# A change to a kernel

A Trainium2 kernel in raw Bass. Each change is traced through the code before it is run; then its result is given, and at the end why.

## The inputs

From the reference program:

~~~python
kernel_name = 'mk_adj_ffn_d2_adj_r2_7a9acd'
~~~

The reference program's inputs, by name, type and shape:

~~~text
x: float32 [64, 128, 128]
adj: float32 [64, 128, 128]
nodemask: float32 [64, 128]
L0_gnn_weight: float32 [128, 128]
L0_gnn_bias: float32 [128]
L0_ffn_router_w: float32 [8, 128]
L0_ffn_w1: float32 [8, 128, 128]
L0_ffn_b1: float32 [8, 128]
L0_ffn_w2: float32 [8, 128, 128]
L0_ffn_b2: float32 [8, 128]
L1_gnn_W: float32 [128, 128]
L1_gnn_b: float32 [128]
L1_gnn_a1: float32 [128]
L1_gnn_a2: float32 [128]
L1_gnn_att_b: float32 []
L1_ffn_Wr: float32 [128, 8]
L1_ffn_br: float32 [8]
L1_ffn_W1: float32 [8, 128, 256]
L1_ffn_b1: float32 [8, 256]
L1_ffn_W2: float32 [8, 256, 128]
L1_ffn_b2: float32 [8, 128]
L1_ffn_gamma: float32 [128]
L1_ffn_beta: float32 [128]
~~~

## The kernel

This version passes the check below. Parts that the changes do not touch are left out, as marked.

~~~python
import concourse.bass as bass
from concourse import mybir
from contextlib import ExitStack
fp32 = mybir.dt.float32
fp16 = mybir.dt.float16
int32 = mybir.dt.int32
ALU = mybir.AluOpType
ACT = mybir.ActivationFunctionType
AX = mybir.AxisListType
class Count:
    def __init__(self, sem, free=0):
        self.sem, self.free = sem, free
    def wait(self, eng, n):
        eng.wait_ge(self.sem, n + self.free)
class Chain:
    def __init__(self, eng, sem, base=0):
        self.eng, self.sem, self.base, self.n = eng, sem, base, 0
    def __call__(self, ins):
        self.n += 1
        ins.then_inc(self.sem, 1)
        self.eng.wait_ge(self.sem, self.base + self.n)
def graph_network(nc, x, adj, nodemask, g0_w, g0_b, f0_router, f0_w1, f0_b1, f0_w2, f0_b2,
                  g1_w, g1_b, g1_a1, g1_a2, g1_attb, f1_wr, f1_br, f1_w1, f1_b1, f1_w2, f1_b2,
                  gamma, beta, out):
    B, N, D = x.shape
    E = f0_router.shape[0]
    F = f1_w1.shape[2]
    HALVES = F // D
    T = 4
    GW = T * N
    G = B // T
    CAPACITY = float(-(-B * N * 5 // (4 * E)))
    EPS = 1e-5
    WS = 64.0
    BIG = -3.0e38
    ctx = ExitStack()
    with ctx:
        def sb(name, shape, dt=fp32):
            return ctx.enter_context(nc.sbuf_tensor(name, shape, dt))
        credits = []
        def count(name, free=0):
            c = Count(ctx.enter_context(nc.semaphore(name)), free)
            if free:
                credits.append(c)
            return c
        def sem(name):
            return ctx.enter_context(nc.semaphore(name))
        X = sb("X", [128, B * D])
# ... lines 49 to 52 left out
        XN = sb("XN", [128, 2, GW])
        ZT = sb("ZT", [128, 2, GW])
        stats = sb("stats", [128, B, 6])
        rstd = sb("rstd", [128, B])
        nmr = sb("nmr", [128, B])
        ln_a = sb("ln_a", [128, B])
        ln_b = sb("ln_b", [128, B])
        ln_c = sb("ln_c", [128, B])
        ident = sb("ident", [128, 128])
        ident16 = sb("ident16", [128, 128], fp16)
        ones = sb("ones", [128, 128])
        selector = sb("selector", [128, E, 128], fp16)
        rank = sb("rank", [128, E])
        two_ones = sb("two_ones", [128, 128], fp16)
        rows_in = sb("rows_in", [128, 128])
        cols = sb("cols", [128, 128])
        g0w = sb("g0w", [128, D])
        g0b = sb("g0b", [128, D])
        g1w = sb("g1w", [128, D])
        g1b = sb("g1b", [128, D])
        avec = sb("avec", [128, 4])
        attb = sb("attb", [128, 1])
# ... lines 75 to 77 left out
        bet = sb("bet", [128, D])
        epst = sb("epst", [128, 1])
        router = sb("router", [128, 2 * E], fp16)
        raw = sb("raw", [128, 2 * E * D + 2 * E * F])
# ... lines 82 to 92 left out
        mb1 = sb("mb1", [128, E * F], fp16)
        mb2 = sb("mb2", [E, D])
        mbt = XTh[0:64, 0:E * F]
        wTh, wTl = sb("wTh", [128, D], fp16), sb("wTl", [128, D], fp16)
        v12 = sb("v12", [128, 2])
        v1h, v1l = sb("v1h", [128, 128], fp16), sb("v1l", [128, 128], fp16)
        v2h, v2l = sb("v2h", [128, 128], fp16), sb("v2l", [128, 128], fp16)
        att_const = sb("att_const", [128, 1])
        lg = [ZT[:, 0, :], sb("gates", [128, B * E]), ZT[:, 1, :], adj_in[:, 3, :]]
        small = [sb(f"small{i}", [128, B]) for i in range(3)]
        cpad = sb("cpad", [128, 2, T, 128], fp16)
        cT = sb("cT", [128, 2, GW], fp16)
        h32 = adj_in
        hc32 = ZT
        hh = sb("hh", [128, 4, GW], fp16)
        hl = sb("hl", [128, 4, GW], fp16)
        def in_raw(k, n=2):
            return raw[:, k * GW:(k + n) * GW].rearrange("p (a c) -> p a c", a=n)
        sig, att = in_raw(0), in_raw(2)
        H = raw[:, 4 * GW:4 * GW + 2 * T * (D + 1)].rearrange("p (a t d) -> p a t d", a=2, t=T)
        g1b_rows = sb("g1b_rows", [128, T, D], fp16)
        mask2 = sb("mask2", [128, B])
        frac = sb("frac", [128, 2, 3 * T])
        xsum = sb("xsum", [128, B])
        r = [sb(f"r{i}", [B, E]) for i in range(6)]
        rc = [sb(f"rc{i}", [B, 1]) for i in range(8)]
        diag = sb("diag", [B, 4, B])
        gate = sb("gate", [128, 4, B])
        index = sb("index", [128, 2 * B], int32)
        mix = sb("mix", [B, 2, E])
        mixT = sb("mixT", [E, 2, B])
        b2sum = sb("b2sum", [128, D], fp16)
# ... lines 125 to 127 left out
        U = hT
        PS = ctx.enter_context(nc.psum_tensor("PS", [128, 8, 512], fp32))
        def bank(i):
            return PS[:, i, :]
        logits = PS[:, 6:8, :].rearrange("p a c -> p (a c)")
        def first_three(t):
            return t[:, 0:(T - 1) * (D + 1)].rearrange("p (t d) -> p t d", t=T - 1)
        def tile(t, b, n=1, w=128):
            return t[:, bass.ds(b * w, n * w)]
        vec = sem("vec_own")
# ... lines 138 to 170 left out
        exp_in = sem("exp_in")
        exp_out = sem("exp_out")
# ... lines 173 to 224 left out
        CG = 4
        CB = CG * T
        CHUNKS = B // CB
# ... lines 228 to 250 left out
        SMALL, BIG_LOADS = 16 * (15 + 1 + 3 + 2), 16 * 4
        @block.gpsimd
        def _(g_):
            own = Chain(g_, pool)
            own(g_.memset(ident[:, :], 0.0))
            own(g_.affine_select(out=ident[:, :], in_=ident[:, :], compare_op=ALU.not_equal, fill=1.0,
                                 base=0, pattern=[[-1, 128]], channel_multiplier=1))
            own(g_.memset(ones[:, :], 1.0))
            own(g_.memset(epst[:, :], EPS))
            own(g_.memset(two_ones[:, :], 0.0))
            own(g_.memset(two_ones[0:1, :], 1.0))
            own(g_.memset(two_ones[32:33, :], 1.0))
            own(g_.memset(b2w[:, :], 0.0))
            own(g_.memset(mb1[:, :], 0.0))
            own(g_.memset(cpad[:, :, :, :], 0.0))
            for e in range(E):
                own(g_.memset(rank[:, e:e + 1], float(E - e)))
            g_.sem_inc(ident_made, 1)
            def add_row(g, row):
                return g_.tensor_tensor(tile(X, g, 1, GW).rearrange("p (t d) -> p t d", t=T),
                                        tile(X, g, 1, GW).rearrange("p (t d) -> p t d", t=T),
                                        row[:, :].unsqueeze(1).broadcast_to([128, T, D]), ALU.add)
            def low(dst, src, high):
                own(g_.tensor_scalar(src, src, WS, None, ALU.mult))
                own(g_.tensor_tensor(dst, src, high, ALU.subtract))
                g_.sem_inc(split_low, 1)
            g_.wait_ge(split_high, 1)
            low(mb1[32:33, :], mb1raw[32:33, :], mbt[32:33, :])
# ... lines 279 to 300 left out
            def attend(g, p):
                sig_ready.wait(g_, g + 1)
                att_used.wait(g_, g - 1)
                g_.tensor_tensor(att[:, p, :], sig[:, p, :], tile(adjT, g, 1, GW), ALU.mult).then_inc(att_ready.sem, 1)
            def residual(g, p):
                u_saved.wait(g_, g + 1)
                g_.tensor_tensor(tile(X, g, 1, GW), U[:, p, :], tile(X, g, 1, GW), ALU.add).then_inc(x3_ready.sem, 1)
# ... lines 308 to 323 left out
            def fetch(g, p):
                n4l_saved.wait(g_, g + 1)
                f_made.wait(g_, (g - 1) * T)
                for dst, src in ((hh, XTh), (hl, XTl)):
                    ins = g_.tensor_copy(dst[:, p, :], tile(src, g, 1, GW))
                ins.then_inc(x_fetched.sem, 1)
# ... lines 330 to 333 left out
        def _(act):
            own = Chain(act, scl)
            def load(dst, src):
                act.dma_start(dst, src).then_inc(weights_loaded, 16)
# ... lines 338 to 364 left out
            def sqrt(k):
                act.wait_ge(moments, k)
                act.activation(ln_a[:, :], ln_c[:, :], ACT.Sqrt, bias=epst[:, :]).then_inc(sqrt_done, 1)
            def norm(dst, g, ready, rows=range(T)):
                for j in rows:
                    ins = act.activation(dst[:, j * D:(j + 1) * D], X[:, bass.ds(g * GW + j * D, D)], ACT.Identity,
                                         bias=nmr[:, bass.ds(g * T + j, 1)], scale=rstd[:, bass.ds(g * T + j, 1)])
                ins.then_inc(ready.sem, 1)
            act.wait_ge(weights_loaded, SMALL)
            act.wait_ge(ident_made, 1)
            own(act.activation(ident16[:, :], ident[:, :], ACT.Copy))
            act.wait_ge(prep_pe, 1)
            own(act.activation(cols[:, 0:B + 2 * E], bank(6)[:, 0:B + 2 * E], ACT.Copy))
            own(act.activation(wTh[:, :], bank(6)[:, 128:256], ACT.Copy, scale=WS))
            own(act.activation(v12[:, :], bank(6)[:, 256:258], ACT.Copy, scale=WS))
            own(act.activation(v1h[:, :], v12[:, 0:1].broadcast_to([128, 128]), ACT.Copy))
            own(act.activation(v2h[:, :], v12[:, 1:2].broadcast_to([128, 128]), ACT.Copy))
            own(act.activation(router[:, 0:E], cols[:, B:B + E], ACT.Copy, scale=WS))
            own(act.activation(att_const[:, :], bank(6)[:, 258:259], ACT.Identity, bias=attb[:, :]))
            act.sem_inc(prep_hi, 1)
            def highs(*pairs):
                for dst, src in pairs:
                    own(act.activation(dst, src, ACT.Copy, scale=WS))
                act.sem_inc(split_high, 1)
            highs((mb1[0:1, :], mb1raw[0:1, :]), (mbt[32:33, :], mb1raw[32:33, :]))
            act.wait_ge(big_loaded, BIG_LOADS)
            highs((w1h[:, :], w1raw), (w2h[:, :], w2raw), (b2w[0:E, :], b2raw[0:E, :]),
                  (b2w[32:32 + E, :], b2raw[32:32 + E, :]), (b2t[64:64 + E, :], b2raw[64:64 + E, :]))
            sqrt(1)
            act.wait_ge(ln_ready, 1)
            def save_adj(g, q):
                adj_turned.wait(act, g + 1)
                act.activation(tile(adjT, g, 1, GW), bank(q % 2), ACT.Copy).then_inc(adjT_saved.sem, 1)
            def save_z(g, p):
                z_made.wait(act, g + 1)
                o_made.wait(act, g - 1)
                act.activation(ZT[:, p, :], bank(2 + p), ACT.Copy).then_inc(z_saved.sem, 1)
            def n1_norm(g, p):
                z_made.wait(act, g - 1)
                norm(XN[:, p, :], g, xn_act, (0, 1, 2))
            def g0_step(g, q):
                if not (isinstance(g, int) and g + 2 >= G):
                    n1_norm(g + 2, q % 2)
                    save_adj(g + 2, q + 2)
                if not (isinstance(g, int) and g + 1 >= G):
                    save_z(g + 1, (q + 1) % 2)
# ... lines 411 to 423 left out
            def n2_norm(g, p):
                n2_turned.wait(act, g - 1)
                n2_added.wait(act, g - 1)
                norm(XN[:, p, :], g, n2_act, (0, 1))
            def n2_high(g, p):
                n2_turned.wait(act, g + 1)
                act.activation(tile(XTh, g, 1, GW), bank(p), ACT.Copy).then_inc(n2h_saved.sem, 1)
            n2_norm(0, 0)
            with act.Fori(0, G // 2 - 1) as it:
                for p in range(2):
                    n2_norm(it * 2 + (p + 1), 1 - p)
                    n2_high(it * 2 + p, p)
            n2_norm(G - 1, 1)
            n2_high(G - 2, 0)
            n2_high(G - 1, 1)
            highs((m1h[:, :], m1raw))
            act.wait_ge(exp_in, 1)
            act.activation(lg[3], lg[3], ACT.Exp).then_inc(exp_out, 1)
            def gelu(n, k):
                up_made.wait(act, n + 1)
                hc_ready.wait(act, n - 1)
                act.activation(h32[:, k % 2, :], bank(k % 2), ACT.Gelu, bias=cols[:, B + E + k % E:B + E + k % E + 1],
                               scale=1.0 / WS).then_inc(gelu_done.sem, 1)
            def high(n, k):
                hc_ready.wait(act, n + 1)
                down_made.wait(act, n - 3)
                act.activation(hh[:, k % 4, :], hc32[:, k % 2, :], ACT.Copy).then_inc(hh_ready.sem, 1)
            gelu(0, 0)
            for k in range(E):
                gelu(k + 1, (k + 1) % E)
                high(k, k)
            with act.Fori(1, G - 1) as it:
                for k in range(E):
                    gelu(it * E + (k + 1), (k + 1) % E)
                    high(it * E + k, k)
            for k in range(E):
                if k < E - 1:
                    gelu((G - 1) * E + k + 1, k + 1)
                high((G - 1) * E + k, k)
            sqrt(3)
            act.wait_ge(ln_ready, 3)
            def n3_norm(g, p):
                n3_turned.wait(act, g - 1)
                norm(XN[:, p, :], g, n3_ready)
            def n3_high(g, p):
                n3_turned.wait(act, g + 1)
                act.activation(hh[:, p, :], bank(0), ACT.Copy).then_inc(n3h_saved.sem, 1)
            def sigmoid(g, p):
                scores_made.wait(act, g + 1)
                att_ready.wait(act, g - 1)
                act.activation(sig[:, p, :], bank(1 + p), ACT.Sigmoid, bias=att_const[:, 0:1],
                               scale=1.0 / WS).then_inc(sig_ready.sem, 1)
            def save_h(g, p):
                proj_made.wait(act, g + 1)
                att_used.wait(act, g - 1)
                act.activation(H[:, p, :, 0:D], bank(3 + p).rearrange("p (t d) -> p t d", t=T), ACT.Copy,
                               scale=1.0 / WS).then_inc(h_saved.sem, 1)
            n3_norm(0, 0)
            n3_norm(1, 1)
# ... lines 483 to 505 left out
            def n4_norm(g, p):
                n4_turned.wait(act, g - 1)
                n4_kept.wait(act, g - 1)
                norm(XN[:, p, :], g, n4_act, (0, 1, 2))
            def n4_high(g, p):
                n4_turned.wait(act, g + 1)
                act.activation(tile(XTh, g, 1, GW), bank(6 + p), ACT.Copy).then_inc(n4h_saved.sem, 1)
            n4_norm(0, 0)
            with act.Fori(0, G // 2 - 1) as it:
# ... lines 515 to 520 left out
            act.wait_ge(route_dve, 2)
            act.activation(r[1][:, :], r[1][:, :], ACT.Exp).then_inc(route_act, 1)
            act.wait_ge(route_dve, 4)
            act.activation(r[1][:, :], r[1][:, :], ACT.Exp).then_inc(route_act, 1)
            act.wait_ge(route_dve, 5)
            act.activation(rc[5][:, :], rc[5][:, :], ACT.Exp).then_inc(route_act, 1)
            def gelu2(b, k):
                f_made.wait(act, b + 1)
                h_turned.wait(act, b - 3)
                act.activation(h32[:, k % 4, :], bank(k % 2), ACT.Gelu, scale=1.0 / WS).then_inc(g_ready.sem, 1)
            def gated(b, k):
                h_turned.wait(act, b + 1)
                y_made.wait(act, b - 3)
                act.activation(hT[:, k % 4, F:2 * F], bank(3 + k % 2 * 2)[:, 0:F], ACT.Copy,
                               scale=gate[:, 1, bass.ds(b, 1)]).then_inc(hT_act.sem, 1)
            def z_norm(b):
                z = tile(adjT, b)
                act.activation(z, z, ACT.Identity, bias=nmr[:, bass.ds(b, 1)],
                               scale=rstd[:, bass.ds(b, 1)]).then_inc(norm_ready.sem, 1)
            def z_root(c):
                act.wait_ge(z_moments, c + 1)
                at = bass.ds(c * CB, CB)
                act.activation(ln_a[:, at], ln_c[:, at], ACT.Sqrt, bias=epst[:, :]).then_inc(z_sqrt, 1)
            def chunk(c, first=False, last=False):
                for i in range(CG):
# ... lines 546 to 572 left out
        def _(dve):
            own = Chain(dve, vec)
            def low(dst, src, high_part):
                own(dve.scalar_tensor_tensor(dst, src, WS, high_part, ALU.mult, ALU.subtract))
            def finish_stats(k):
                me, qe, mo, qo = (stats[:, :, i] for i in (1, 2, 4, 5))
                own(dve.tensor_tensor(ln_b[:, :], me, mo, ALU.subtract))
                own(dve.tensor_tensor(ln_c[:, :], qe, qo, ALU.add))
                own(dve.scalar_tensor_tensor(ln_b[:, :], ln_b[:, :], 0.25, ln_b[:, :], ALU.mult, ALU.mult))
                own(dve.scalar_tensor_tensor(ln_c[:, :], ln_c[:, :], 1.0 / D, ln_b[:, :], ALU.mult, ALU.add))
                dve.sem_inc(moments, 1)
                own(dve.tensor_tensor(ln_b[:, :], me, mo, ALU.add))
                dve.wait_ge(sqrt_done, k)
                own(dve.reciprocal(rstd[:, :], ln_a[:, :]))
                own(dve.scalar_tensor_tensor(nmr[:, :], ln_b[:, :], -0.5, rstd[:, :], ALU.mult, ALU.mult))
                dve.sem_inc(ln_ready, 1)
            def group_stats(g, rows=range(T)):
                for j in rows:
                    ins = dve.bn_stats(stats[:, bass.ds(g * T + j, 1), :], tile(X, g * T + j))
                return ins
# ... lines 593 to 602 left out
            def norm(g, p, ready, rows=(2, 3)):
                for j in rows:
                    ins = dve.tensor_scalar(XN[:, p, j * D:(j + 1) * D], X[:, bass.ds(g * GW + j * D, D)],
                                            rstd[:, bass.ds(g * T + j, 1)], nmr[:, bass.ds(g * T + j, 1)],
                                            ALU.mult, ALU.add)
                ins.then_inc(ready.sem, 1)
            def n1_norm(g, p):
                z_made.wait(dve, g - 1)
                norm(g, p, xn_dve, (3,))
            def n1_add(g, p):
                o_made.wait(dve, g + 1)
                bias_added.wait(dve, g + 1)
                dve.tensor_tensor(tile(X, g, 1, GW), bank(4 + p), tile(X, g, 1, GW), ALU.add).then_inc(x1_saved.sem, 1)
            def n1_stats(g):
                x1_saved.wait(dve, g + 1)
                group_stats(g).then_inc(own_stats, 1)
            n1_norm(0, 0)
            n1_norm(1, 1)
            dve.wait_ge(prep_hi, 1)
            low(router[:, E:2 * E], cols[:, B:B + E], router[:, 0:E])
            low(wTl[:, :], bank(6)[:, 128:256], wTh[:, :])
            own(dve.tensor_tensor(v1l[:, :], v12[:, 0:1].broadcast_to([128, 128]), v1h[:, :], ALU.subtract))
            own(dve.tensor_tensor(v2l[:, :], v12[:, 1:2].broadcast_to([128, 128]), v2h[:, :], ALU.subtract))
            own(dve.tensor_copy(selector[:, :, :], ident[:, 0:E].unsqueeze(2).broadcast_to([128, E, 128])))
            own(dve.tensor_tensor(selector[:, :, :], selector[:, :, :],
                                  ident[:, 32:32 + E].unsqueeze(2).broadcast_to([128, E, 128]), ALU.add))
            wide_b = g1b[:, :].unsqueeze(1).broadcast_to([128, T, D])
            own(dve.tensor_scalar(g1b_rows[:, :, :], wide_b, WS, None, ALU.mult))
            low(g1b_rows[32:33, :, :], wide_b[32:33], g1b_rows[32:33, :, :])
            own(dve.tensor_tensor(mask2[:, :], cols[:, 0:B], cols[:, 0:B], ALU.mult))
            own(dve.tensor_tensor(pick[:, :], ident[:, 0:B], ident[:, B:2 * B], ALU.add))
            own(dve.tensor_scalar(pick[:, :], pick[:, :], 1.0 / WS, None, ALU.mult))
            dve.sem_inc(prep_done, 1)
            dve.wait_ge(split_high, 2)
            low(w1l[:, :], w1raw, w1h[:, :])
            low(w2l[:, :], w2raw, w2h[:, :])
            low(b2w[64:64 + E, :], b2raw[64:64 + E, :], b2t[64:64 + E, :])
            dve.sem_inc(prep_done, 1)
            n1_norm(2, 0)
            n1_add(0, 0)
            n1_norm(3, 1)
            n1_stats(0)
            n1_add(1, 1)
            with dve.Fori(1, G // 2 - 1) as it:
                for p in range(2):
                    n1_norm(it * 2 + (p + 2), p)
                    n1_stats(it * 2 + (p - 1))
                    n1_add(it * 2 + p, p)
            for g in (G - 2, G - 1):
                n1_stats(g - 1)
                n1_add(g, g % 2)
            n1_stats(G - 1)
            done_stats += G
            dve.wait_ge(own_stats, done_stats)
            finish_stats(2)
            def n2_norm(g, p):
                n2_turned.wait(dve, g - 1)
                n2_added.wait(dve, g - 1)
                norm(g, p, n2_dve)
            def n2_low(g, p):
                n2h_saved.wait(dve, g + 1)
                dve.tensor_tensor(tile(XTl, g, 1, GW), bank(p), tile(XTh, g, 1, GW),
                                  ALU.subtract).then_inc(n2l_saved.sem, 1)
# ... lines 666 to 670 left out
            n2_norm(G - 1, 1)
            n2_low(G - 2, 0)
            n2_low(G - 1, 1)
            dve.wait_ge(logits_made, 1)
            def v3(t):
                return t.rearrange("p (b e) -> p b e", e=E)
            def wide(t):
                return t[:, :].unsqueeze(2).broadcast_to([128, B, E])
            L, O, K, M = lg[0], lg[1][:, :], lg[2], lg[3]
            m1, m2, kk = small
            rank3 = rank[:, :].unsqueeze(1).broadcast_to([128, B, E])
            halves = logits.rearrange("p (b i e) -> p b i e", i=2, e=E)
            own(dve.tensor_scalar(v3(L), halves[:, :, 0, :], 1.0 / WS, None, ALU.mult))
            own(dve.scalar_tensor_tensor(v3(L), halves[:, :, 1, :], 1.0 / WS, v3(L), ALU.mult, ALU.add))
            own(dve.tensor_reduce(m1[:, :], v3(L), AX.X, ALU.max))
            own(dve.tensor_tensor(v3(M), v3(L), wide(m1), ALU.subtract))
            dve.sem_inc(exp_in, 1)
            own(dve.tensor_tensor(v3(K), v3(L), wide(m1), ALU.is_equal))
            own(dve.tensor_tensor(v3(K), v3(K), rank3, ALU.mult))
            own(dve.tensor_reduce(kk[:, :], v3(K), AX.X, ALU.max))
            own(dve.tensor_tensor(v3(O), v3(K), wide(kk), ALU.is_equal))
            own(dve.scalar_tensor_tensor(L, O, BIG, L, ALU.mult, ALU.add))
            own(dve.tensor_reduce(m2[:, :], v3(L), AX.X, ALU.max))
            own(dve.tensor_tensor(v3(K), v3(L), wide(m2), ALU.is_equal))
            own(dve.tensor_tensor(v3(K), v3(K), rank3, ALU.mult))
            own(dve.tensor_reduce(kk[:, :], v3(K), AX.X, ALU.max))
            own(dve.tensor_tensor(v3(K), v3(K), wide(kk), ALU.is_equal))
            own(dve.tensor_tensor(O, O, K, ALU.add))
            dve.wait_ge(exp_out, 1)
            own(dve.tensor_tensor(O, O, M, ALU.mult))
            own(dve.tensor_reduce(m1[:, :], v3(O), AX.X, ALU.add))
            own(dve.reciprocal(m1[:, :], m1[:, :]))
            own(dve.tensor_tensor(v3(O), v3(O), wide(m1), ALU.mult))
            def gates(g, p):
                c_turned.wait(dve, g - 1)
                src = O[:, bass.ds(g * T * E, T * E)].rearrange("p (t e) -> p t e", e=E)
                own_g(dve.tensor_scalar(cpad[:, p, :, 0:E], src, 1.0, None, ALU.mult))
                own_g(dve.tensor_scalar(cpad[:, p, :, 64:64 + E], src, 1.0, None, ALU.mult))
                dve.tensor_tensor(cpad[:, p, :, 32:32 + E], src, cpad[:, p, :, 0:E],
                                  ALU.subtract).then_inc(cpad_ready.sem, 1)
            def gates_copy(g, p):
                c_turned.wait(dve, g + 1)
                if not (isinstance(g, int) and g < 2):
                    down_made.wait(dve, g * E - E)
                dve.tensor_copy(cT[:, p, :], bank(6).bitcast(fp16)[:, 0:GW]).then_inc(c_saved.sem, 1)
            def gate_hidden(n, k):
                gelu_done.wait(dve, n + 1)
                cb_made.wait(dve, n + 1)
                hl_ready.wait(dve, n - 1)
                dve.tensor_tensor(hc32[:, k % 2, :], bank(2 + k % 2), h32[:, k % 2, :],
                                  ALU.mult).then_inc(hc_ready.sem, 1)
            def mask_adj(g):
                dve.tensor_tensor(tile(adjT, g, 1, GW).rearrange("p (t d) -> p t d", t=T),
                                  tile(adjT, g, 1, GW).rearrange("p (t d) -> p t d", t=T),
                                  cols[:, bass.ds(g * T, T)].unsqueeze(2).broadcast_to([128, T, D]),
                                  ALU.mult).then_inc(adj_masked, 1)
            def ffn_add(g, p):
                moe_made.wait(dve, g + 1)
                dve.scalar_tensor_tensor(tile(X, g, 1, GW), bank(4 + p), 1.0 / WS, tile(X, g, 1, GW),
                                         ALU.mult, ALU.add).then_inc(x2_saved.sem, 1)
            def ffn_stats(g, rows):
                x2_saved.wait(dve, g + 1)
                ins = group_stats(g, rows)
                if T - 1 in rows:
                    ins.then_inc(own_stats, 1)
            def extras(g, k, p):
                if k == 1:
                    mask_adj(g)
                elif k == 4:
                    ffn_add(g - 1, p)
                elif k in (5, 6):
                    ffn_stats(g - 1, range(k * 2 - 10, k * 2 - 8))
# ... lines 743 to 773 left out
            def n3_low(g, p):
                n3h_saved.wait(dve, g + 1)
                dve.tensor_tensor(hl[:, p, :], bank(0), hh[:, p, :], ALU.subtract).then_inc(n3l_saved.sem, 1)
# ... lines 777 to 793 left out
            def x3_stats(g):
                x3_ready.wait(dve, g + 1)
                group_stats(g).then_inc(own_stats, 1)
            LINKS3 = 5
            def g1_step(g, q, base):
                if 1 <= base <= G:
                    attended(g - 1, (q - 1) % 2, Chain(dve, frac_own, (g - 1) * LINKS3))
                if base + 2 < G:
                    n3_low(g + 2, q % 2)
                if base >= 2:
                    x3_stats(g - 2)
# ... lines 805 to 816 left out
            def n4_norm(g, p):
                n4_turned.wait(dve, g - 1)
                n4_kept.wait(dve, g - 1)
                norm(g, p, n4_dve, (3,))
            def n4_low(g, p):
                n4_act.wait(dve, g + 1)
                n4_dve.wait(dve, g + 1)
                dve.tensor_scalar(tile(adjT, g, 1, GW), XN[:, p, :], 1.0, None, ALU.mult).then_inc(n4_kept.sem, 1)
                n4h_saved.wait(dve, g + 1)
                dve.tensor_reduce(xsum[:, bass.ds(g * T, T)], bank(6 + p).rearrange("p (t n) -> p t n", t=T),
                                  AX.X, ALU.add)
                dve.tensor_tensor(tile(XTl, g, 1, GW), bank(6 + p), tile(XTh, g, 1, GW),
                                  ALU.subtract).then_inc(n4l_saved.sem, 1)
# ... lines 830 to 837 left out
            n4l_saved.wait(dve, G)
            dve.sem_inc(route_dve, 1)
            dve.wait_ge(route_pe, 1)
            def row(t, n=E):
                return t[:, 0:1].broadcast_to([B, n])
            own(dve.scalar_tensor_tensor(r[0][:, :], bank(2)[0:B, 0:E], 1.0 / N, br[:, :], ALU.mult, ALU.add))
            own(dve.tensor_reduce(rc[0][:, :], r[0][:, :], AX.X, ALU.max))
            own(dve.tensor_tensor(r[1][:, :], r[0][:, :], row(rc[0]), ALU.subtract))
            dve.sem_inc(route_dve, 1)
            dve.wait_ge(route_act, 1)
            own(dve.tensor_reduce(rc[1][:, :], r[1][:, :], AX.X, ALU.add))
            own(dve.reciprocal(rc[1][:, :], rc[1][:, :]))
            own(dve.tensor_tensor(r[2][:, :], r[1][:, :], row(rc[1]), ALU.mult))
            dve.sem_inc(route_dve, 1)
            dve.wait_ge(route_pe, 2)
            own(dve.tensor_scalar(r[3][:, :], bank(3)[0:B, 0:E], float(N), CAPACITY, ALU.mult, ALU.max))
            own(dve.reciprocal(r[4][:, :], r[3][:, :]))
            own(dve.tensor_scalar(r[4][:, :], r[4][:, :], CAPACITY, None, ALU.mult))
            own(dve.tensor_scalar(r[3][:, :], r[3][:, :], CAPACITY, None, ALU.is_gt))
            own(dve.tensor_scalar(r[4][:, :], r[4][:, :], -1.0, None, ALU.add))
            own(dve.tensor_tensor(r[4][:, :], r[4][:, :], r[3][:, :], ALU.mult))
            own(dve.tensor_scalar(r[4][:, :], r[4][:, :], 1.0, None, ALU.add))
            own(dve.tensor_tensor(r[0][:, :], r[2][:, :], r[4][:, :], ALU.mult))
            own(dve.tensor_reduce(rc[0][:, :], r[0][:, :], AX.X, ALU.max))
            own(dve.tensor_tensor(r[1][:, :], r[0][:, :], row(rc[0]), ALU.subtract))
            dve.sem_inc(route_dve, 1)
            dve.wait_ge(route_act, 2)
            own(dve.tensor_reduce(rc[1][:, :], r[1][:, :], AX.X, ALU.add))
            own(dve.reciprocal(rc[1][:, :], rc[1][:, :]))
            own(dve.tensor_tensor(r[0][:, :], r[1][:, :], row(rc[1]), ALU.mult))
            for i, (m, k) in enumerate(((rc[0], rc[2]), (rc[1], rc[3]))):
                own(dve.tensor_reduce(m[:, :], r[0][:, :], AX.X, ALU.max))
                own(dve.tensor_tensor(r[2][:, :], r[0][:, :], row(m), ALU.is_equal))
                own(dve.tensor_tensor(r[2][:, :], r[2][:, :], rank[0:B, :], ALU.mult))
                own(dve.tensor_reduce(k[:, :], r[2][:, :], AX.X, ALU.max))
                if i == 0:
                    own(dve.tensor_tensor(r[2][:, :], r[2][:, :], row(k), ALU.is_equal))
                    own(dve.scalar_tensor_tensor(r[0][:, :], r[2][:, :], BIG, r[0][:, :], ALU.mult, ALU.add))
            own(dve.tensor_tensor(rc[5][:, :], rc[1][:, :], rc[0][:, :], ALU.subtract))
            dve.sem_inc(route_dve, 1)
            dve.wait_ge(route_act, 3)
            own(dve.tensor_scalar(rc[6][:, :], rc[5][:, :], 1.0, None, ALU.add))
            own(dve.reciprocal(rc[6][:, :], rc[6][:, :]))
            own(dve.tensor_tensor(rc[7][:, :], rc[5][:, :], rc[6][:, :], ALU.mult))
            for i, (c, w) in enumerate(((rc[2], rc[6]), (rc[3], rc[7]))):
                own(dve.tensor_scalar(mix[:, i, :], rank[0:B, :], c[:, 0:1], w[:, 0:1], ALU.is_equal, ALU.mult))
            own(dve.tensor_tensor(mix[:, 0, :], mix[:, 0, :], mix[:, 1, :], ALU.add))
            for c in (rc[2], rc[3]):
                own(dve.tensor_scalar(c[:, :], c[:, :], -float(F), float(E * F), ALU.mult, ALU.add))
            for i, c in enumerate((rc[6], rc[7], rc[2], rc[3])):
                own(dve.tensor_scalar(diag[:, i, :], ident[0:B, 0:B], c[:, 0:1], None, ALU.mult))
# ... lines 889 to 903 left out
            def gated(b, k):
                h_turned.wait(dve, b + 1)
                y_made.wait(dve, b - 3)
                dve.tensor_scalar(hT[:, k % 4, 0:F], bank(2 + k % 2 * 2)[:, 0:F], gate[:, 0, bass.ds(b, 1)], None,
                                  ALU.mult).then_inc(hT_dve.sem, 1)
            def z_sum(b, k):
                y_made.wait(dve, b + 1)
                dve.tensor_tensor(tile(adjT, b), bank(6 + k % 2)[:, 0:D], tile(adjT, b), ALU.add).then_inc(y_saved.sem, 1)
            def z_stats(b):
                y_saved.wait(dve, b + 1)
                dve.bn_stats(stats[:, bass.ds(b, 1), :], tile(adjT, b)).then_inc(z_own, 1)
            def z_begin(c, link):
                at = bass.ds(c * CB, CB)
                me, qe, mo, qo = (stats[:, at, i] for i in (1, 2, 4, 5))
                dve.wait_ge(z_own, c * CB + CB)
                link(dve.tensor_tensor(ln_b[:, at], me, mo, ALU.subtract))
                link(dve.tensor_tensor(ln_c[:, at], qe, qo, ALU.add))
                link(dve.scalar_tensor_tensor(ln_b[:, at], ln_b[:, at], 0.25, ln_b[:, at], ALU.mult, ALU.mult))
                link(dve.scalar_tensor_tensor(ln_c[:, at], ln_c[:, at], 1.0 / D, ln_b[:, at], ALU.mult, ALU.add))
                dve.sem_inc(z_moments, 1)
                link(dve.tensor_tensor(ln_b[:, at], me, mo, ALU.add))
            def z_end(c, link):
                at = bass.ds(c * CB, CB)
                dve.wait_ge(z_sqrt, c + 1)
                link(dve.reciprocal(rstd[:, at], ln_a[:, at]))
                link(dve.scalar_tensor_tensor(nmr[:, at], ln_b[:, at], -0.5, rstd[:, at], ALU.mult, ALU.mult))
                dve.sem_inc(z_ln, 1)
            def finish_group(g):
                norm_ready.wait(dve, g * T + T)
                dve.tensor_tensor(tile(adjT, g, 1, GW).rearrange("p (t d) -> p t d", t=T),
                                  tile(adjT, g, 1, GW).rearrange("p (t d) -> p t d", t=T),
                                  gam[:, :].unsqueeze(1).broadcast_to([128, T, D]), ALU.mult).then_inc(out_own, 1)
                xb_ready.wait(dve, g + 1)
                dve.wait_ge(out_own, g + 1)
                dve.tensor_tensor(tile(X, g, 1, GW), tile(adjT, g, 1, GW), tile(X, g, 1, GW),
                                  ALU.add).then_inc(out_ready.sem, 1)
            LINKS = 7
# ... lines 941 to 967 left out
        def _(pe):
            def product(dst, parts, **kw):
                for i, (a, c) in enumerate(parts):
                    ins = pe.matmul(dst, a, c, start=(i == 0), stop=(i == len(parts) - 1))
                return ins
            def turn_adj(g, loads, q):
                pe.wait_ge(group_loaded[q], loads * 16)
                adjT_saved.wait(pe, g - 1)
                for j in range(T):
                    ins = pe.transpose(bank(q % 2)[:, j * N:(j + 1) * N], adj_in[:, q, j * N:(j + 1) * N], ident[:, :])
                ins.then_inc(adj_turned.sem, 1)
            def prepare():
                pe.wait_ge(weights_loaded, SMALL)
                pe.wait_ge(ident_made, 1)
                pe.transpose(bank(6)[:, 0:B + 2 * E], rows_in[0:B + 2 * E, :], ident[0:B + 2 * E, 0:B + 2 * E])
                pe.transpose(bank(6)[:, 128:256], g1w[:, :], ident[:, :])
                pe.matmul(bank(6)[:, 256:258], g1w[:, :], avec[:, 0:2], start=True, stop=True)
                b_wide = avec[:, 2:3].broadcast_to([128, 128])
                pe.matmul(bank(6)[:, 258:259], b_wide, avec[:, 0:1], start=True, stop=False)
                pe.matmul(bank(6)[:, 258:259], b_wide, avec[:, 1:2], start=False, stop=True).then_inc(prep_pe, 1)
            def g0_z(g, p):
                xn_act.wait(pe, g + 1)
                xn_dve.wait(pe, g + 1)
                adjT_saved.wait(pe, g + 1)
                z_saved.wait(pe, g - 1)
                for j in range(T):
                    ins = pe.matmul(bank(2 + p)[:, j * N:(j + 1) * N], XN[:, p, j * D:(j + 1) * D],
                                    adjT[:, bass.ds(g * GW + j * N, N)], start=True, stop=True)
                ins.then_inc(z_made.sem, 1)
            def g0_out(g, p):
                z_saved.wait(pe, g + 1)
                x1_saved.wait(pe, g - 1)
                for j in range(T):
                    ins = pe.matmul(bank(4 + p)[:, j * D:(j + 1) * D], ZT[:, p, j * N:(j + 1) * N], g0w[:, :],
                                    start=True, stop=True)
                ins.then_inc(o_made.sem, 1)
            def g0_step(g, it, q):
                if q < 2 or not isinstance(g, int):
                    turn_adj(g + 2, it + (1 if q < 2 else 2), (q + 2) % 4)
                g0_out(g, q % 2)
                if not (isinstance(g, int) and g + 1 >= G):
                    g0_z(g + 1, (q + 1) % 2)
# ... lines 1010 to 1019 left out
            def n2_turn(g, p):
                n2_act.wait(pe, g + 1)
                n2_dve.wait(pe, g + 1)
                n2l_saved.wait(pe, g - 1)
                for j in range(T):
                    ins = pe.transpose(bank(p)[:, j * N:(j + 1) * N], XN[:, p, j * D:(j + 1) * D], ident[:, :])
                ins.then_inc(n2_turned.sem, 1)
            def route(g):
                n2l_saved.wait(pe, g + 1)
                for j in range(T):
                    xh, xl = (tile(t, g * T + j) for t in (XTh, XTl))
                    pe.matmul(logits[:, bass.ds((g * T + j) * 2 * E, 2 * E)], xh, router[:, :],
                              start=True, stop=False, skip_group_check=True)
                    ins = pe.matmul(logits[:, bass.ds((g * T + j) * 2 * E, E)], xl, router[:, 0:E],
                                    start=False, stop=True, skip_group_check=True)
                return ins
# ... lines 1036 to 1044 left out
            def turn_gates(g, p):
                cpad_ready.wait(pe, g + 1)
                if not (isinstance(g, int) and g < 1):
                    c_saved.wait(pe, g)
                for j in range(T):
                    ins = pe.transpose(bank(6).bitcast(fp16)[:, j * N:(j + 1) * N], cpad[:, p, j, :], ident16[:, :])
                ins.then_inc(c_turned.sem, 1)
            def up(g, k):
                n = g * E + k
                gelu_done.wait(pe, n - 1)
                e = k % E
                w = slice(e * D, (e + 1) * D)
                xh, xl = (tile(t, g, 1, GW) for t in (XTh, XTl))
                product(bank(k % 2), [(w1h[:, w], xh), (w1l[:, w], xh), (w1h[:, w], xl)]).then_inc(up_made.sem, 1)
            def spread(g, k, p):
                n = g * E + k
                hc_ready.wait(pe, n - 1)
                if k == 0:
                    c_saved.wait(pe, g + 1)
                pe.matmul(bank(2 + k % 2), selector[:, k, :], cT[:, p, :], start=True, stop=True).then_inc(cb_made.sem, 1)
            def down(g, k, p):
                n = g * E + k
# ... lines 1067 to 1083 left out
            LAG = 3
            def first_step(g, k, p, last=False):
                up(g, k)
                spread(g, k, p)
                if k == 1 and not last:
                    turn_gates(g + 1, 1 - p)
# ... lines 1090 to 1112 left out
            def n3_turn(g, p):
                n3_ready.wait(pe, g + 1)
                if not (isinstance(g, int) and g < 1):
                    n3l_saved.wait(pe, g)
                for j in range(T):
                    ins = pe.transpose(bank(0)[:, j * N:(j + 1) * N], XN[:, p, j * D:(j + 1) * D], ident[:, :])
                ins.then_inc(n3_turned.sem, 1)
# ... lines 1120 to 1140 left out
            def g1_attend(g, p):
                att_ready.wait(pe, g + 1)
                h_saved.wait(pe, g + 1)
                u_saved.wait(pe, g - 1)
                for j in range(T - 1):
                    pe.matmul(first_three(bank(6 + p))[:, j, :], att[:, p, j * N:(j + 1) * N], H[:, p, j, :],
                              start=True, stop=True)
                if not (isinstance(g, int) and g < 1):
                    last_read.wait(pe, g)
                pe.matmul(bank(5)[:, 0:D + 1], att[:, p, (T - 1) * N:], H[:, p, T - 1, :],
                          start=True, stop=True).then_inc(att_used.sem, 1)
# ... lines 1152 to 1188 left out
            n4l_saved.wait(pe, G)
            pe.transpose(bank(6)[0:E, 0:B], mix[:, 0, :], ident[0:B, 0:B]).then_inc(route_pe, 1)
            pe.wait_ge(route_dve, 7)
            pe.matmul(bank(7)[:, 0:D], mixT[:, :, :].rearrange("e k b -> e (k b)"), mb2[:, :],
# ... lines 1193 to 1195 left out
            AHEAD = 2
            def experts(b, n):
                _, v = nc.values_load_multi_w_load_instructions(
                    index[0:1, bass.ds(b * 2, 2 * n)], engines=(mybir.EngineType.PE,), min_val=0, max_val=(E - 1) * F,
                    skip_runtime_bounds_check_because="the index of an expert's first column")
                return [(v[2 * i], v[2 * i + 1]) for i in range(n)]
            def ffn_up(b, k, es):
                g_ready.wait(pe, b - 1)
                s = slice(k % T * N, (k % T + 1) * N)
                xh, xl = hh[:, k // T % 2, s], hl[:, k // T % 2, s]
                for i, e in enumerate(es):
                    at = bass.ds(e, F)
                    ins = product(bank(k % 2)[:, i * F:(i + 1) * F], [(xh, m1h[:, at]), (xh, m1l[:, at]), (xl, m1h[:, at]),
                                                                      (two_ones[:, :], mb1[:, at])])
                ins.then_inc(f_made.sem, 1)
            def ffn_turn(b, k):
                g_ready.wait(pe, b + 1)
                hT_act.wait(pe, b - 1)
                hT_dve.wait(pe, b - 1)
                for i in range(2 * HALVES):
                    ins = pe.transpose(bank(2 + k % 2 * 2 + i // HALVES)[:, i % HALVES * N:(i % HALVES + 1) * N],
                                       h32[:, k % 4, i * N:(i + 1) * N], ident[:, :])
                ins.then_inc(h_turned.sem, 1)
            def ffn_down(b, k, es):
                hT_act.wait(pe, b + 1)
                hT_dve.wait(pe, b + 1)
                y_saved.wait(pe, b - 1)
                parts = [(hT[:, k % 4, (i * HALVES + h) * N:(i * HALVES + h + 1) * N], m2raw[:, bass.ds(e + h * D, D)])
                         for i, e in enumerate(es) for h in range(HALVES)]
                parts.append((pick[:, bass.ds(b, 1)].broadcast_to([128, N]), b2sum[:, :]))
                product(bank(6 + k % 2)[:, 0:D], parts).then_inc(y_made.sem, 1)
# ... lines 1227 to 1232 left out
            def group_round(it, q, last=False):
                es = experts(it * (2 * T) + q * T, T if last else T + AHEAD)
                for k in range(T):
                    if not (last and k >= T - AHEAD):
                        if k == T - AHEAD:
                            x_fetched.wait(pe, it * 2 + (q + 2))
                        ffn_up(it * (2 * T) + (q * T + k + AHEAD), q * T + k + AHEAD, es[k + AHEAD])
                    if not (last and k == T - 1):
                        ffn_turn(it * (2 * T) + (q * T + k + 1), k + 1)
                    ffn_down(it * (2 * T) + (q * T + k), k, es[k])
# ... lines 1243 to 1247 left out
_INS = ['x', 'adj', 'nodemask', 'L0_gnn_weight', 'L0_gnn_bias', 'L0_ffn_router_w', 'L0_ffn_w1', 'L0_ffn_b1',
        'L0_ffn_w2', 'L0_ffn_b2', 'L1_gnn_W', 'L1_gnn_b', 'L1_gnn_a1', 'L1_gnn_a2', 'L1_gnn_att_b', 'L1_ffn_Wr',
        'L1_ffn_br', 'L1_ffn_W1', 'L1_ffn_b1', 'L1_ffn_W2', 'L1_ffn_b2', 'L1_ffn_gamma', 'L1_ffn_beta']
def kernel(**inputs):
# ... lines 1252 to 1257 left out
    for name in _INS:
# ... lines 1259 to 1262 left out
        args.append(nc.dram_tensor(f"in_{name}", a.shape, _mybir.dt.from_np(a.dtype), kind="ExternalInput").ap())
    shape = arrays["in_x"].shape
    args.append(nc.dram_tensor("out_dram", shape, _mybir.dt.float32, kind="ExternalOutput").ap())
# ... lines 1266 to 1269 left out
~~~

## The check

Each version is built for the chip and then run in the instruction-level simulator with its race detector on. The run must end, and the outputs must be finite and agree with the reference within bounds. A version can fail by a data race, a semaphore race, a deadlock, NaN or inf, wrong values, a read of memory that it has not written, or a refusal by the build. The simulator fills memory that was never written with NaN and refuses most reads of bytes that still belong to an earlier tile.

## Change 1, to the kernel above

~~~diff
--- before.py
+++ after.py
@@ -62,6 +62,7 @@
         ident16 = sb("ident16", [128, 128], fp16)
         ones = sb("ones", [128, 128])
         selector = sb("selector", [128, E, 128], fp16)
+        pair = sb("pair", [128, E])
         rank = sb("rank", [128, E])
         two_ones = sb("two_ones", [128, 128], fp16)
         rows_in = sb("rows_in", [128, 128])
@@ -112,6 +113,7 @@
         H = raw[:, 4 * GW:4 * GW + 2 * T * (D + 1)].rearrange("p (a t d) -> p a t d", a=2, t=T)
         g1b_rows = sb("g1b_rows", [128, T, D], fp16)
         mask2 = sb("mask2", [128, B])
+        s_warm = sb("s_warm", [128, 1])
         frac = sb("frac", [128, 2, 3 * T])
         xsum = sb("xsum", [128, B])
         r = [sb(f"r{i}", [B, E]) for i in range(6)]
@@ -265,6 +267,7 @@
             own(g_.memset(cpad[:, :, :, :], 0.0))
             for e in range(E):
                 own(g_.memset(rank[:, e:e + 1], float(E - e)))
+            own(g_.tensor_tensor(pair[:, :], ident[:, 0:E], ident[:, 32:32 + E], ALU.add))
             g_.sem_inc(ident_made, 1)
             def add_row(g, row):
                 return g_.tensor_tensor(tile(X, g, 1, GW).rearrange("p (t d) -> p t d", t=T),
@@ -380,6 +383,8 @@
             own(act.activation(v1h[:, :], v12[:, 0:1].broadcast_to([128, 128]), ACT.Copy))
             own(act.activation(v2h[:, :], v12[:, 1:2].broadcast_to([128, 128]), ACT.Copy))
             own(act.activation(router[:, 0:E], cols[:, B:B + E], ACT.Copy, scale=WS))
+            own(act.activation(g1b_rows[:, :, :], g1b[:, :].unsqueeze(1).broadcast_to([128, T, D]), ACT.Copy, scale=WS))
+            own(act.activation(selector[:, :, :], pair[:, :].unsqueeze(2).broadcast_to([128, E, 128]), ACT.Copy))
             own(act.activation(att_const[:, :], bank(6)[:, 258:259], ACT.Identity, bias=attb[:, :]))
             act.sem_inc(prep_hi, 1)
             def highs(*pairs):
@@ -438,7 +443,7 @@
             n2_high(G - 1, 1)
             highs((m1h[:, :], m1raw))
             act.wait_ge(exp_in, 1)
-            act.activation(lg[3], lg[3], ACT.Exp).then_inc(exp_out, 1)
+            act.activation(small[1][:, :], small[1][:, :], ACT.Exp, scale=1.0 / WS).then_inc(exp_out, 1)
             def gelu(n, k):
                 up_made.wait(act, n + 1)
                 hc_ready.wait(act, n - 1)
@@ -461,6 +466,7 @@
                     gelu((G - 1) * E + k + 1, k + 1)
                 high((G - 1) * E + k, k)
             sqrt(3)
+            own(act.activation(s_warm[:, :], epst[:, :], ACT.Sigmoid))
             act.wait_ge(ln_ready, 3)
             def n3_norm(g, p):
                 n3_turned.wait(act, g - 1)
@@ -623,26 +629,22 @@
             low(wTl[:, :], bank(6)[:, 128:256], wTh[:, :])
             own(dve.tensor_tensor(v1l[:, :], v12[:, 0:1].broadcast_to([128, 128]), v1h[:, :], ALU.subtract))
             own(dve.tensor_tensor(v2l[:, :], v12[:, 1:2].broadcast_to([128, 128]), v2h[:, :], ALU.subtract))
-            own(dve.tensor_copy(selector[:, :, :], ident[:, 0:E].unsqueeze(2).broadcast_to([128, E, 128])))
-            own(dve.tensor_tensor(selector[:, :, :], selector[:, :, :],
-                                  ident[:, 32:32 + E].unsqueeze(2).broadcast_to([128, E, 128]), ALU.add))
             wide_b = g1b[:, :].unsqueeze(1).broadcast_to([128, T, D])
-            own(dve.tensor_scalar(g1b_rows[:, :, :], wide_b, WS, None, ALU.mult))
             low(g1b_rows[32:33, :, :], wide_b[32:33], g1b_rows[32:33, :, :])
             own(dve.tensor_tensor(mask2[:, :], cols[:, 0:B], cols[:, 0:B], ALU.mult))
             own(dve.tensor_tensor(pick[:, :], ident[:, 0:B], ident[:, B:2 * B], ALU.add))
             own(dve.tensor_scalar(pick[:, :], pick[:, :], 1.0 / WS, None, ALU.mult))
             dve.sem_inc(prep_done, 1)
+            n1_norm(2, 0)
+            n1_add(0, 0)
             dve.wait_ge(split_high, 2)
             low(w1l[:, :], w1raw, w1h[:, :])
+            n1_norm(3, 1)
+            n1_stats(0)
+            n1_add(1, 1)
             low(w2l[:, :], w2raw, w2h[:, :])
             low(b2w[64:64 + E, :], b2raw[64:64 + E, :], b2t[64:64 + E, :])
             dve.sem_inc(prep_done, 1)
-            n1_norm(2, 0)
-            n1_add(0, 0)
-            n1_norm(3, 1)
-            n1_stats(0)
-            n1_add(1, 1)
             with dve.Fori(1, G // 2 - 1) as it:
                 for p in range(2):
                     n1_norm(it * 2 + (p + 2), p)
@@ -680,27 +682,27 @@
             m1, m2, kk = small
             rank3 = rank[:, :].unsqueeze(1).broadcast_to([128, B, E])
             halves = logits.rearrange("p (b i e) -> p b i e", i=2, e=E)
-            own(dve.tensor_scalar(v3(L), halves[:, :, 0, :], 1.0 / WS, None, ALU.mult))
-            own(dve.scalar_tensor_tensor(v3(L), halves[:, :, 1, :], 1.0 / WS, v3(L), ALU.mult, ALU.add))
+            own(dve.tensor_copy(v3(L), halves[:, :, 0, :]))
+            own(dve.tensor_tensor(v3(L), halves[:, :, 1, :], v3(L), ALU.add))
             own(dve.tensor_reduce(m1[:, :], v3(L), AX.X, ALU.max))
             own(dve.tensor_tensor(v3(M), v3(L), wide(m1), ALU.subtract))
-            dve.sem_inc(exp_in, 1)
-            own(dve.tensor_tensor(v3(K), v3(L), wide(m1), ALU.is_equal))
-            own(dve.tensor_tensor(v3(K), v3(K), rank3, ALU.mult))
+            own(dve.scalar_tensor_tensor(v3(K), v3(M), 0.0, rank3, ALU.is_equal, ALU.mult))
             own(dve.tensor_reduce(kk[:, :], v3(K), AX.X, ALU.max))
             own(dve.tensor_tensor(v3(O), v3(K), wide(kk), ALU.is_equal))
-            own(dve.scalar_tensor_tensor(L, O, BIG, L, ALU.mult, ALU.add))
+            own(dve.scalar_tensor_tensor(L, O, BIG, M, ALU.mult, ALU.add))
             own(dve.tensor_reduce(m2[:, :], v3(L), AX.X, ALU.max))
+            dve.sem_inc(exp_in, 1)
             own(dve.tensor_tensor(v3(K), v3(L), wide(m2), ALU.is_equal))
             own(dve.tensor_tensor(v3(K), v3(K), rank3, ALU.mult))
             own(dve.tensor_reduce(kk[:, :], v3(K), AX.X, ALU.max))
             own(dve.tensor_tensor(v3(K), v3(K), wide(kk), ALU.is_equal))
+            dve.wait_ge(exp_out, 1)
+            own(dve.tensor_scalar(m1[:, :], m2[:, :], 1.0, None, ALU.add))
+            own(dve.reciprocal(m1[:, :], m1[:, :]))
+            own(dve.tensor_tensor(m2[:, :], m2[:, :], m1[:, :], ALU.mult))
+            own(dve.tensor_tensor(v3(O), v3(O), wide(m1), ALU.mult))
+            own(dve.tensor_tensor(v3(K), v3(K), wide(m2), ALU.mult))
             own(dve.tensor_tensor(O, O, K, ALU.add))
-            dve.wait_ge(exp_out, 1)
-            own(dve.tensor_tensor(O, O, M, ALU.mult))
-            own(dve.tensor_reduce(m1[:, :], v3(O), AX.X, ALU.add))
-            own(dve.reciprocal(m1[:, :], m1[:, :]))
-            own(dve.tensor_tensor(v3(O), v3(O), wide(m1), ALU.mult))
             def gates(g, p):
                 c_turned.wait(dve, g - 1)
                 src = O[:, bass.ds(g * T * E, T * E)].rearrange("p (t e) -> p t e", e=E)
@@ -850,14 +852,9 @@
             own(dve.tensor_tensor(r[2][:, :], r[1][:, :], row(rc[1]), ALU.mult))
             dve.sem_inc(route_dve, 1)
             dve.wait_ge(route_pe, 2)
-            own(dve.tensor_scalar(r[3][:, :], bank(3)[0:B, 0:E], float(N), CAPACITY, ALU.mult, ALU.max))
-            own(dve.reciprocal(r[4][:, :], r[3][:, :]))
-            own(dve.tensor_scalar(r[4][:, :], r[4][:, :], CAPACITY, None, ALU.mult))
-            own(dve.tensor_scalar(r[3][:, :], r[3][:, :], CAPACITY, None, ALU.is_gt))
-            own(dve.tensor_scalar(r[4][:, :], r[4][:, :], -1.0, None, ALU.add))
-            own(dve.tensor_tensor(r[4][:, :], r[4][:, :], r[3][:, :], ALU.mult))
-            own(dve.tensor_scalar(r[4][:, :], r[4][:, :], 1.0, None, ALU.add))
-            own(dve.tensor_tensor(r[0][:, :], r[2][:, :], r[4][:, :], ALU.mult))
+            own(dve.tensor_scalar(r[3][:, :], bank(3)[0:B, 0:E], float(N) / CAPACITY, 1.0, ALU.mult, ALU.max))
+            own(dve.reciprocal(r[3][:, :], r[3][:, :]))
+            own(dve.tensor_tensor(r[0][:, :], r[2][:, :], r[3][:, :], ALU.mult))
             own(dve.tensor_reduce(rc[0][:, :], r[0][:, :], AX.X, ALU.max))
             own(dve.tensor_tensor(r[1][:, :], r[0][:, :], row(rc[0]), ALU.subtract))
             dve.sem_inc(route_dve, 1)
~~~

### Trace

1. The diff, in order.
- New SBUF tensor `pair` [128, E] fp32 and new SBUF tensor `s_warm` [128, 1].
- GpSimd: `pair` = two slices of `ident` added, before `sem_inc(ident_made, 1)`.
- ACT: writes `g1b_rows` and `selector` before `prep_hi`.
- ACT: the Exp moves from `lg[3]` to `small[1]` in place, scale 1/WS, between `exp_in` and `exp_out`.
- ACT: an added Sigmoid from `epst` into `s_warm` after `sqrt(3)`.
- DVE: three preparation instructions go. The `w1l`, `w2l` and `b2w` lows are interleaved with the first n1 steps, and the second `prep_done` increment moves after `n1_add(1, 1)`.
- DVE: the gate computation on L, O, K, M, m1, m2, kk is rewritten, and `exp_in` moves later.
- DVE: the capacity arithmetic uses only `r[3]`, no longer `r[4]`.

2. Sizes. T = 4 with N = 128 gives GW = 512. `logits` spans banks 6 and 7, 1024 columns, viewed as (b, 2, e), so B*E = 512. `extras` with k up to 6 fits E = 8, hence B = 64 and G = 16. `pair` costs 32 bytes per partition and `s_warm` 4, so no space sum is needed.

3. Who writes `pair` before ACT reads it? `ident` is finished by `own(g_.affine_select(...))`, which waits for its completion. The add is also wrapped in `own`, so its write is complete before `g_.sem_inc(ident_made, 1)`. ACT holds `act.wait_ge(ident_made, 1)` before its preparation block. Both operands of the add are SBUF fp32, which GpSimd may read. `pair` holds 1 at p = e and at p = 32 + e, the same values the removed DVE copy and add gave `selector`. Closed by the `own` wait.

4. Does moving `selector` and `g1b_rows` to ACT leave a reader unordered? `g1b` is an input that DVE formerly read after `prep_hi`, an increment ACT makes only after `act.wait_ge(weights_loaded, SMALL)`. ACT now reads it after that same wait. The `g1b_rows` instruction is in ACT's `own`, complete before `act.sem_inc(prep_hi, 1)`. DVE's remaining `low(g1b_rows[32:33, :, :], ...)` follows `dve.wait_ge(prep_hi, 1)`, so its read and overwrite of row 32 are ordered. Its formula WS*g1b minus the high part is unchanged. `selector` is complete even before the first `prep_done`. Output shapes [128, 4, 128] and [128, 8, 128] match their broadcast inputs.

5. Reordered DVE preparation. `n1_norm(2, 0)` waits for `z_made` of group 0. `n1_add(0, 0)` needs `o_made` 1 and `bias_added` 1, and `n1_add(1, 1)` needs two of each. Could a producer of these wait for what DVE now does later? ACT's `highs` for `split_high` 2 come before its `sqrt(1)`, and depend on `big_loaded` and its own chain, not on `n1_add`. In the printed PE helpers `g0_z` and `g0_out` there is no `prep_done` wait, and `w1l` is first used in `up`. The PE driver that waits on `prep_done` is left out, so its threshold cannot be read. No printed line forms a cycle.

6. The n1 steps in order: norm(2), add(0), low w1, norm(3), stats(0), add(1), low w2, low b2w, then the loop from it = 1 with norm(4), stats(1), add(2). The relative order of the n1 steps is the old one, so counts and XN slots are unchanged.

7. Gate values. L is now 64 times the logits. M = L - m1, so M is 0 at the maximum. The fused K = (M == 0) * rank3 equals the former is_equal and mult. L = O*BIG + M gives -3e38 at the chosen expert and M elsewhere, finite. m2 is 64 times (second minus first). Exp with scale 1/64 gives e, then m1 = 1/(1+e) and m2 = e/(1+e). These are the two normalised weights. The arithmetic is sound if m2 is read at the right times.

8. Which buffer does ACT's Exp touch? `m1, m2, kk = small` makes `m2` the tensor `small[1]`. ACT runs `act.wait_ge(exp_in, 1)` then `act.activation(small[1][:, :], small[1][:, :], ACT.Exp, scale=1.0 / WS)`, a write over m2. Its read is ordered: `own(dve.tensor_reduce(m2[:, :], v3(L), AX.X, ALU.max))` completes before `dve.sem_inc(exp_in, 1)`.

9. Is the write of m2 ordered against every DVE reader of the old value? The instruction directly after the increment is `own(dve.tensor_tensor(v3(K), v3(L), wide(m2), ALU.is_equal))`, which reads `small[1]`. DVE's next wait on ACT is `dve.wait_ge(exp_out, 1)`, four instructions later. ACT has no wait between `exp_in` and the Exp that covers this is_equal. With `exp_in` at 1, both the DVE read and the ACT write may proceed on [128, 64] of `small[1]`. The engines run separate streams, which the Trainium skill's architecture page says synchronize only through semaphores.

10. Did the earlier form have the same overlap? It exponentiated `lg[3]` (M), and between `exp_in` and `exp_out` DVE touched L, K, O, m1, m2 and kk but never M. The new alias is therefore what introduces the conflict. If ACT wins, the equality compares L with exp values, K may match nothing, kk becomes 0 and every K element becomes 1. That is the numeric consequence, behind the unordered access itself.

11. Readers after `exp_out`: `m1 = m2 + 1` and `m2 * m1` are ordered by the wait, and each is chained by `own`. M is read by DVE only.

12. Capacity: max(N*x/CAPACITY, 1) then reciprocal equals 1 below capacity and CAPACITY/(N*x) above, the former factor. With N = 128 and CAPACITY = 1280 the scale is 0.1, a rounding difference only. `r[3]` is written, inverted and read through `own`. No printed later line reads `r[4]`.

13. `s_warm`: `epst` was written by GpSimd before `ident_made`, the Sigmoid output has no reader, and `own` waits for it. It closes.

14. Weighing: the one fault on printed lines is the m2 read against ACT's in-place write, unordered on every schedule because no semaphore joins them. The unseen PE wait on `prep_done` is only a reservation. The forecast is that the race detector reports a data race on `small[1]` before any value comparison.

Verdict before the run: it fails with a data race (chance of passing: 3 in 100).

### Result

The version failed with a data race.

~~~text
RaceCondition: Single-core race (core 0)
READ(small1) without proper synchronization with prior op WRITE(small1) which is Activation instruction #174, but this READ is only synchronized with Activation instructions through #172.
Prior Instruction I-956 : ACT Activation wait:S[exp_in]>=1 out=[dt.float32@small1_set:[[64, 128], [1, 64]]] in=[dt.float32@small1_set:[[64, 128], [1, 64]], 0, 0.015625, 0] func=ActivationFunctionType.Exp  update:S[exp_out]++1
Current Instruction I-3186 : DVE TensorTensor out=[dt.float32@ZT_set+512:[[1024, 128], [1, 512]]] in=[dt.float32@ZT_set:[[1024, 128], [1, 512]], dt.float32@small1_set:[[64, 128], [1, 64], [0, 8]]] op=AluOpType.is_equal  update:S[vec_own]++1
~~~

## Trying a fix

Step 9 found this fault: the prior write is ACT's Exp on `small1` (#174, I-956), the current read is DVE's `is_equal` (I-3186), which is synchronized with ACT only through #172. The repair must put that reader's completion before `exp_in`.

~~~diff
--- before.py
+++ after.py
@@ -692,6 +692,6 @@
             own(dve.scalar_tensor_tensor(L, O, BIG, M, ALU.mult, ALU.add))
             own(dve.tensor_reduce(m2[:, :], v3(L), AX.X, ALU.max))
+            own(dve.tensor_tensor(v3(K), v3(L), wide(m2), ALU.is_equal))
             dve.sem_inc(exp_in, 1)
-            own(dve.tensor_tensor(v3(K), v3(L), wide(m2), ALU.is_equal))
             own(dve.tensor_tensor(v3(K), v3(K), rank3, ALU.mult))
             own(dve.tensor_reduce(kk[:, :], v3(K), AX.X, ALU.max))
~~~

`own` waits for the `is_equal` to complete before `exp_in` rises, so ACT overwrites `small[1]` after its last old-value reader. The next DVE readers of `m2` follow `exp_out`. No count or allocation changes, and the three instructions left before `exp_out` touch only K, `kk` and `rank3`. The remaining risk is a later fault hidden by this race, such as a left-out wait on `prep_done` or a left-out reader of `r[4]`; neither seems likely. Chance of passing: 89 in 100.

The patched version passed the check.

The run confirms the order for the check; the patched version was not run on a chip. The patch cures the fault: ACT overwrites `small[1]` only once the last DVE reader of its old value has completed. It gives up the overlap of that one `is_equal` with Exp and keeps the rest of the change. The forecast's doubts about `prep_done` and `r[4]` rested on left-out lines; the run met no fault there. The check asked for no other mend. The try's "must" is too strong: giving Exp an output buffer that DVE does not touch in that window, and reading it after `exp_out`, would also remove the conflict.

## Why change 1 failed

The rule comes from the code and the message: a write on one engine needs a semaphore that puts it after the other engine's last read of the old bytes. Before the change, Exp also ran in place, but on `lg[3]`, and DVE did not touch M between `exp_in` and `exp_out`.

A chip would be exposed too: the Trainium skill's "Trainium Architecture — The Big Picture" calls unsynced concurrent access to the same memory a real hazard.

The trace in hindsight. The forecast of a data race was right. Step 9 decided it, and step 8 correctly closed the opposite direction, the reduce before `exp_in`. Recounting B = 64, E = 8, CAPACITY = 1280 and the factor 0.1 agrees. Step 5 rested partly on left-out PE lines about `prep_done`; the patched version keeps that reordering, so its pass settles the doubt for the check, not for a chip. Step 10's wrong-mask outcome was not run. The trace named no second fault, and the run of the patched version showed none.

To carry over. When a write on one engine is moved to a different buffer, list the other engines' instructions that read or write that buffer under any alias, and check that a semaphore orders each of them before or after the write. An instruction between the signal that releases the write and the wait for its completion is ordered only if some other wait orders it.
